# A change to a kernel

A Trainium2 kernel in raw Bass. Each change is traced through the code before it is run; then its result is given, and at the end why.

## The inputs

The reference program's inputs, by name, type and shape:

~~~text
L0_attn_hidden_states: float32 [4, 1024, 256]
L0_attn_Wq: float32 [256, 256]
L0_attn_bq: float32 [256]
L0_attn_Wk: float32 [256, 256]
L0_attn_bk: float32 [256]
L0_attn_Wv: float32 [256, 256]
L0_attn_bv: float32 [256]
L0_attn_Wo: float32 [256, 256]
L0_attn_bo: float32 [256]
L0_attn_emb_rel_k: float32 [1, 9, 16]
L0_attn_emb_rel_v: float32 [1, 9, 16]
L0_ffn_gate_w: float32 [256, 8]
L0_ffn_gate_b: float32 [8]
L0_ffn_w1: float32 [8, 256, 1024]
L0_ffn_w3: float32 [8, 256, 1024]
L0_ffn_w2: float32 [8, 1024, 256]
~~~

## The kernel

This version passes the check below. Parts that the changes do not touch are left out, as marked.

~~~python
import concourse.bass as bass
from concourse import mybir
from contextlib import ExitStack
F32 = mybir.dt.float32
BF16 = mybir.dt.bfloat16
F16 = mybir.dt.float16
ALU = mybir.AluOpType
ACT = mybir.ActivationFunctionType
AX = mybir.AxisListType
P = 128
NB, L, E = 4, 1024, 256
H, D = 16, 16
T = NB * L
NT = T // P
TB = L // P
KC = E // P
CH = 512
NC = T // CH
CT = CH // P
W = 4
NM = 2 * W + 1
HG = 4
NG = NB * H // HG
# ... lines 24 to 27 left out
X = 8
F = 1024
FC = F // P
TS = 2 * P
XE = E + 4
NS = 2 * T // TS + X - 1
N_ZERO = NS * TS // P // 6
# ... lines 35 to 40 left out
def after(eng, sem, value):
    if not (isinstance(value, int) and value <= 0):
        eng.wait_ge(sem, value)
def scratch(nc):
    def dram(name, shape, dt):
        return nc.dram_tensor(name, shape, dt, kind="Internal").ap()
    return dict(
# ... lines 48 to 51 left out
        vx=dram("vx_rows", [T, H * VW], F32),
        sq=dram("q_stack", [NB, H // HG, HG, ROWS, L], BF16),
        sk=dram("k_stack", [NB, H // HG, HG, ROWS, L], BF16),
        xs=dram("slot_rows", [NS * TS, XE], F32),
        moe=dram("expert_sums", [T + P, E], F32),
    )
def norm_and_project(nc, c, dr, x, Wq, bq, Wk, bk, Wv, bv, rel_k, gate_w, gate_b, band, dst, meta, spare, table, iota_e, slot_expert):
    with ExitStack() as ctx:
        def sb(name, shape, dt=F32):
            return ctx.enter_context(nc.sbuf_tensor("a_" + name, shape, dt))
# ... lines 62 to 70 left out
        relk = sb("relk", [P, NM])
        hmask = sb("hmask", [P, 8])
        rk = sb("rk", [P, NM, 8])
# ... lines 74 to 86 left out
        vx = sb("vx", [P, CT, H, VW])
# ... lines 88 to 104 left out
        RELW = NM * H
# ... lines 106 to 114 left out
        with nc.Block() as block:
            @block.sync
            def _(sp):
# ... lines 118 to 123 left out
                sp.dma_start(bvb[:], bv.rearrange("(o e) -> o e", o=1).broadcast_to([P, E])).then_inc(w_in, 16)
# ... lines 125 to 128 left out
                sp.dma_start(gb[:], gate_b.rearrange("(o e) -> o e", o=1).broadcast_to([P, X])).then_inc(w_in, 16)
                sp.wait_ge(const_ok, 1)
                for a in (dr["k"], dr["v"]):
                    for r in (0, W + T):
                        sp.dma_start(a[r:r + W, :], zpad[:]).then_inc(st_pad, 16)
                def put_xn(n):
                    sp.wait_ge(xn_ok, n + 1)
                    sp.dma_start(rows_view(dr["xn"])[n], xn[:]).then_inc(st_xn, 16)
                    if not isinstance(n, int) or n + 1 < NC:
                        sp.dma_start(xt[:], x_v[n + 1]).then_inc(x_in, 16)
                def put_part(n, b, u, p):
                    sp.wait_ge(part_ok[p], n + 1)
                    for a, (stack, (j0, j1, step)) in enumerate(((dr["sq"], Q_PLACES[p]), (dr["sk"], K_PLACES[p]))):
                        count = len(range(j0, j1, step))
                        for k in range(KC):
# ... lines 144 to 146 left out
                            sp.dma_start(rows[:, j0:j1:step, :], src.broadcast_to([P, count, CH])).then_inc(st_part[p], 16)
                def chunk(n, u, b):
# ... lines 149 to 151 left out
                    sp.dma_start(rows_view(dr["v"], W)[n], vrow[:]).then_inc(st_v, 16)
                    sp.dma_start(rows_view(dr["vx"])[n], vx[:].rearrange("p i h v -> p i (h v)")).then_inc(st_v, 16)
                    sp.wait_ge(krow_ok, n + 1)
                    sp.dma_start(rows_view(dr["q"])[n], qrow[:]).then_inc(st_rows, 16)
                    sp.dma_start(rows_view(dr["k"], W)[n], krow[:]).then_inc(st_rows, 16)
# ... lines 157 to 170 left out
            def _(pool):
# ... lines 172 to 184 left out
                nc.gpsimd.tensor_tensor(rk[:], relk[:].rearrange("p (m o) -> p m o", o=1).broadcast_to([P, NM, 8]),
                                        hmask[:].rearrange("p (o h) -> p o h", o=1).broadcast_to([P, NM, 8]),
                                        ALU.mult).then_inc(const_ok, 1)
            @block.vector
            def _(dve):
                def normed(n):
# ... lines 191 to 198 left out
                    nc.vector.tensor_tensor(mv[:, 0, :], st[:, :, 1], st[:, :, 4], ALU.add)
                    nc.vector.tensor_tensor(mv[:, 1, :], st[:, :, 1], st[:, :, 4], ALU.subtract)
                    link(nc.vector.tensor_tensor(mv[:, 2, :], st[:, :, 2], st[:, :, 5], ALU.add), 2)
                    nc.vector.tensor_scalar(mv[:, 0, :], mv[:, 0, :], 0.5, None, ALU.mult)
                    nc.vector.tensor_scalar(mv[:, 2, :], mv[:, 2, :], 1.0 / E, EPS, ALU.mult, ALU.add)
                    link(nc.vector.scalar_tensor_tensor(out=mv[:, 1, :], in0=mv[:, 1, :], scalar=0.25, in1=mv[:, 1, :],
                                                        op0=ALU.mult, op1=ALU.mult), 3)
                    nc.vector.tensor_tensor(std[:], mv[:, 1, :], mv[:, 2, :], ALU.add).then_inc(var_ok, 1)
                    dve.wait_ge(std_ok, n + 1)
                    link(nc.vector.reciprocal(rstd[:], std[:]), 4)
                    after(dve, tp_ok, n)
                    after(dve, st_xn, 16 * n)
# ... lines 211 to 214 left out
                def values(n):
                    dve.wait_ge(v_ok, n + 1)
                    after(dve, st_v, 32 * n)
                    for u in range(2):
                        src = pv[:, u, :].rearrange("p (i e) -> p i e", i=2)
                        b = bvb[:].rearrange("p (o e) -> p o e", o=1).broadcast_to([P, 2, E])
                        nc.vector.tensor_tensor(vrow[:, 2 * u:2 * u + 2, :], src, b, ALU.add)
                        for i in range(2):
                            last = nc.vector.tensor_tensor(
                                vx[:, 2 * u + i, :, 0:D], src[:, i, :].rearrange("p (h d) -> p h d", d=D),
                                bvb[:].rearrange("p (h d) -> p h d", d=D), ALU.add)
                    last.then_inc(v_out, 1)
                def relative(n):
                    dve.wait_ge(rel_ok, n + 1)
                    for i in range(CT):
                        o = (i % 2) * RG
                        nc.vector.tensor_tensor(logits[:, n * CT + i, :], pv[:, i // 2, o + RELW:o + RG], gb[:], ALU.add)
                        src = pv[:, i // 2, o:o + RELW].rearrange("p (c m h) -> p c m h", c=2, m=NM)
                        for k in range(KC):
                            last = nc.vector.tensor_tensor(
                                band[:, n * CT + i, :, k * 8:(k + 1) * 8], src[:, k, :, :],
                                c["edge"][:, n * CT + i, :].rearrange("p (m o) -> p m o", o=1).broadcast_to([P, NM, 8]),
                                ALU.add)
                    last.then_inc(rel_out, 1)
                def chunk(n, u, b):
# ... lines 240 to 243 left out
                    after(dve, part_ok[2], n)
# ... lines 245 to 247 left out
                    after(dve, st_part[2], 16 * 2 * KC * n)
# ... lines 249 to 254 left out
            def _(act):
# ... lines 256 to 263 left out
                def chunk(n, u, b):
                    more = not isinstance(n, int) or n + 1 < NC
                    if more:
                        root(n + 1)
                    act.wait_ge(qk_ok, n + 1)
                    after(act, rest_ok, n)
# ... lines 270 to 275 left out
                    after(act, st_part[0], 16 * 2 * KC * n)
                    nc.scalar.copy(part[0][:], qkT[:]).then_inc(part_ok[0], 1)
                    if more:
                        keep_normed(n + 1, 1 - u)
                    act.wait_ge(rows_ok, n + 1)
                    after(act, st_rows, 32 * n)
# ... lines 282 to 290 left out
                    after(act, part_ok[2], n)
                    after(act, st_part[1], 16 * 2 * KC * n)
# ... lines 293 to 300 left out
            def _(pe):
                def columns(n):
                    pe.wait_ge(xn_ok, n + 1)
                    after(pe, xnT_ok, n)
# ... lines 305 to 308 left out
                def chunk(n, u, b):
                    pe.wait_ge(xnT_ok, n + 1)
                    for a in range(2 * KC):
                        m = a % KC
                        if m == 0:
                            after(pe, (qrow_ok, krow_ok)[a // KC], n)
# ... lines 315 to 317 left out
                    last.then_inc(qk_ok, 1)
                    after(pe, rel_out, n)
                    for i in range(CT):
                        for k in range(KC):
                            last = nc.tensor.matmul(pv[:, i // 2, (i % 2) * E:(i % 2 + 1) * E], xnT[:, u, k, i * P:(i + 1) * P],
                                                    w["v"][:, k, :], start=(k == 0), stop=(k == KC - 1))
                    last.then_inc(v_ok, 1)
                    if not isinstance(n, int) or n + 1 < NC:
                        columns(n + 1)
                    pe.wait_ge(qkT_ok, n + 1)
                    for a in range(2):
                        for i in range(CT):
                            for k in range(KC):
                                o = (i % 2) * E + k * P
                                last = nc.tensor.transpose(pqk[:, 2 * a + i // 2, o:o + P],
                                                           qkT[:, a * KC + k, i * P:(i + 1) * P], c["ident"][:])
                    last.then_inc(rows_ok, 1)
                    pe.wait_ge(v_out, n + 1)
                    for i in range(CT):
                        for k in range(KC):
                            o = (i % 2) * RG + k * NM * 8
                            last = nc.tensor.matmul(pv[:, i // 2, o:o + NM * 8], qkT[:, k, i * P:(i + 1) * P],
                                                    rk[:].rearrange("p m h -> p (m h)"), start=True, stop=True)
                        o = (i % 2) * RG + RELW
                        for k in range(KC):
                            last = nc.tensor.matmul(pv[:, i // 2, o:o + X], xnT[:, u, k, i * P:(i + 1) * P], gw[:, k, :],
                                                    start=(k == 0), stop=(k == KC - 1))
                    last.then_inc(rel_ok, 1)
                columns(0)
                pe.wait_ge(w_in, 16 * N_LOAD)
                pe.wait_ge(const_ok, 7)
                chunks(pe, chunk)
# ... lines 350 to 356 stand in the diff
    X1 = TB * HG
    B1, B2, BP = 2, 3, 4
    with ExitStack() as ctx:
        def sb(name, shape, dt=F32):
            return ctx.enter_context(nc.sbuf_tensor("t_" + name, shape, dt))
        def ps(name, shape, dt=F32):
            return ctx.enter_context(nc.psum_tensor("t_" + name, shape, dt))
        def sem(name):
            return ctx.enter_context(nc.semaphore("t_" + name))
        def sems(name):
            return [sem(f"{name}{i}") for i in range(2)]
        q1 = sb("q1", [P, 2, HG, L], BF16)
        k1 = sb("k1", [P, 2, HG, L], BF16)
        q2 = sb("q2", [P, 2, HG, L], BF16)
        k2 = sb("k2", [P, 2, HG, L], BF16)
        vx = sb("vx", [P, 2, TB, HG * VW])
        pr = sb("pr", [P, BP, HG, CH])
        mx = sb("mx", [P, HG, TB])
        seen = sb("seen", [P, 2, L], BF16)
        mb = sb("mb", [P, HG, TB])
        mparts = sb("mparts", [P, 4, HG, TB], BF16)
        mt = sb("mt", [2 * HG * TB, P], BF16)
        ot = sb("ot", [P, CH])
        zero = sb("zero", [P, 1, XE])
# ... lines 381 to 387 stand in the diff
        mul_ok, sum_ok, band_ok, bmax_ok = sem("mul_ok"), sem("sum_ok"), sem("band_ok"), sem("bmax_ok")
        fold_ok = sem("fold_ok")
        s1 = ps("s1", [P, B1, L])
        s2 = ps("s2", [P, B2, CH])
        po = ps("po", [P, CH])
        in1, in2, vin, ones_ok = sems("in1_"), sems("in2_"), sems("vin"), sem("ones_ok")
        zeros_ok, wsum_ok, wsum_in = sem("zeros_ok"), sem("wsum_ok"), sems("wsum_in")
        s1_ok, mx_ok, chain, mparts_ok, mt_ps_ok, mt_ok, m_in = (
            sem("s1_ok"), sem("mx_ok"), sem("chain"), sem("mparts_ok"), sem("mt_ps_ok"), sem("mt_ok"), sem("m_in"))
        s2_ok, exp_ok, pv_ok, ot_ok, otT_ok, oa_ok = (
            sem("s2_ok"), sem("exp_ok"), sem("pv_ok"), sem("ot_ok"), sem("otT_ok"), sem("oa_ok"))
        sq = dr["sq"].rearrange("b g h r c -> (b g) r h c")
        sk = dr["sk"].rearrange("b g h r c -> (b g) r h c")
        vd = dr["vx"].rearrange("(b i p) (g v) -> b g p i v", p=P, i=TB, v=HG * VW)
        def turn(u, n):
            return (u * XS + n) % B2
        def freed(g, u, n):
            return g * XS + n - 2 + (1 if u == 0 and n < 2 else 0)
        def value_turn(k):
            half, i = k // TB, k % TB
            return half * TB * HG + max((12, 13, 14)[i] if i < 3 else 0, HG * (i + 1) + 2)
        def far_pieces(tile, half):
            a, b = max(tile * P - W, half * CH), min(tile * P + P + W, half * CH + CH)
            return [(a - half * CH, b - a, a - (tile * P - W))] if a < b else []
        def load_window(eng, t, u, came):
            eng.dma_start(qw[:, u, :], q_v[t]).then_inc(came[u], 16)
            eng.dma_start(kw[:, u, :], bass.AP(k_v[t].tensor, k_v[t].offset, [[E, P], [1, NM * E]])).then_inc(came[u], 16)
        q_v = dr["q"].rearrange("(n p) e -> n p e", p=P)
        k_v = dr["k"][0:T, :].rearrange("(n p) e -> n p e", p=P)
        with nc.Block() as block:
            @block.sync
            def _(sp):
                def load1(g, u):
                    for dst, src in ((q1, sq), (k1, sk)):
                        sp.dma_start(dst[0:ROWS, u], src[g]).then_inc(in1[u], 16)
                def load2(g, b, gg, u):
                    for dst, src in ((q2, sq), (k2, sk)):
                        sp.dma_start(dst[0:ROWS, u], src[g]).then_inc(in2[u], 16)
                    sp.dma_start(vx[:, u], vd[b, gg]).then_inc(vin[u], 16)
                def maximum(g, u):
                    sp.wait_ge(mt_ok, g + 1)
                    for j in range(MROWS):
                        sp.dma_start(q2[ROWS + j:ROWS + j + 1, u].rearrange("o h (i t) -> o (h i) t", t=P),
                                     mt[j * HG * TB:(j + 1) * HG * TB, :]).then_inc(m_in, 16)
                zeros = dr["xs"].rearrange("(z r p) e -> z p r e", p=P, r=6)
                load1(0, 0)
                load_window(sp, 0, 0, win_early)
# ... lines 435 to 462 stand in the diff
                step(10, 3, 0, 0)
                step(11, 3, 1, 1)
                step(12, 3, 2, 0)
                step(13, 3, 3, 1, more1=False)
                step(14, 0, 0, 0, more1=False, more2=False)
                sp.wait_ge(sums_out, 16)
            @block.gpsimd
            def _(pool):
                for u in range(2):
                    nc.gpsimd.memset(k2[ROWS:ROWS + MROWS, u], 1.0).then_inc(ones_ok, 1)
                pool.wait_ge(ones_ok, 2)
                nc.gpsimd.memset(zero[:], 0.0).then_inc(zero_ok, 1)
                pool.wait_ge(zero_ok, 1)
                nc.gpsimd.tensor_copy(zero[:, 0, E:E + 1], spare[:]).then_inc(zero_ok, 1)
                xn_v = dr["xn"].rearrange("(c i p) e -> c p i e", p=P, i=CT)
                def window_products(t, u, k, more=True):
                    if t < TB + 2:
                        pool.wait_ge(win_early[u], 32 * (k + 1))
                    else:
                        pool.wait_ge(win_in[u], 32 * (k + 1 - (TB + 2) // 2))
                    held = kw[:, u, :].rearrange("p (m e) -> p m e", m=NM)
                    nc.gpsimd.tensor_tensor(held, held, qw[:, u:u + 1, :].broadcast_to([P, NM, E]), ALU.mult).then_inc(mul_ok, 1)
                    terms = kw[:, u, :].rearrange("p (q d) -> p q d", d=D)
                    pool.wait_ge(mul_ok, t + 1)
                    for f in range(FOLDS):
                        w = D >> (f + 1)
                        if f < FOLDS - 1:
                            nc.gpsimd.tensor_tensor(terms[:, :, 0:w], terms[:, :, 0:w], terms[:, :, w:2 * w],
# ... lines 491 to 502 stand in the diff
                    nc.gpsimd.tensor_copy(xn[:, m % 2, :, E:XE], meta[:, m * CT:(m + 1) * CT, :]).then_inc(meta_ok, 1)
                def send(t):
                    m = t // CT
                    if t == 0:
                        pool.wait_ge(zero_out, 16 * N_ZERO)
                    if t % CT == 0:
                        if 1 < m + 1 < NC:
                            load_rows(m + 1)
                        pool.wait_ge(xn_in[m % 2], 16 * (m // 2 + 1))
                        pool.wait_ge(meta_ok, m + 1)
                    for k in range(2):
                        nc.gpsimd.indirect_dma_start(
                            out=dr["xs"], out_offset=bass.IndirectOffsetOnAxis(ap=dst[:, t, k:k + 1], axis=0),
                            in_=xn[:, m % 2, t % CT, :], in_offset=None).then_inc(sent[m % 2], 16)
                load_rows(0)
                load_rows(1)
                for t in range(NT):
                    window_products(t, t % 2, t // 2, more=TB <= t < NT - 2)
                    if t >= TB:
                        for r in range((t - TB) * NT // (NT - TB), (t - TB + 1) * NT // (NT - TB)):
                            send(r)
                for u in range(2):
                    pool.wait_ge(sent[u], 16 * NT)
            @block.tensor
            def _(pe):
                def pass1(g, u, n):
                    h, i, buf = n // TB, n % TB, n % B1
                    if n == 0:
                        after(pe, mt_ok, g)
                    after(pe, mx_ok, g * X1 + n - B1 + 1)
                    for half in range(2):
                        last = nc.tensor.matmul(s1[:, buf, half * CH:(half + 1) * CH], q1[0:ROWS, u, h, i * P:(i + 1) * P],
                                                k1[0:ROWS, u, h, half * CH:(half + 1) * CH], start=True, stop=True)
                    last.then_inc(s1_ok, 1)
                def pass2(g, u, n):
                    half, i, h, bank = n // (TB * HG), n // HG % TB, n % HG, turn(u, n)
                    after(pe, exp_ok, freed(g, u, n))
# ... lines 540 to 547 left out
                def values(g, u, k):
                    half, i = k // TB, k % TB
                    pe.wait_ge(exp_ok, g * XS + HG * (k + 1))
                    if i == 0:
                        after(pe, oa_ok, 2 * g + half)
                    for h in range(HG):
# ... lines 554 to 566 left out
                def group(g, u, k, more=True, carried=True):
# ... lines 568 to 570 left out
                    if more:
                        pe.wait_ge(in1[1 - u], 32 * (k + u))
                    done = 0
                    for n in range(XS):
                        pass2(g, u, n)
                        while more and done < min(X1, -(-X1 * (n + 1) // QUOTA)):
                            pass1(g + 1, 1 - u, done)
                            done += 1
                        if n == 2 and carried:
                            values(g - 1, 1 - u, 2 * TB - 1)
                        if n == 7 and carried:
                            output_rows(g - 1, 1)
                        if n == TB * HG + 7:
                            output_rows(g, 0)
                        for k in range(2 * TB - 1):
                            if n == value_turn(k):
                                values(g, u, k)
                        if n == XS - MLEAD and more:
                            maximum_rows(g + 1)
                pe.wait_ge(ones_ok, 2)
                pe.wait_ge(in1[0], 32)
                for n in range(X1):
                    pass1(0, 0, n)
                maximum_rows(0)
                group(0, 0, 1, carried=False)
                with pe.Fori(0, NG // 2 - 1) as r:
                    group(2 * r + 1, 1, r + 1)
                    group(2 * r + 2, 0, r + 2)
                group(NG - 1, 1, NG // 2, more=False)
                values(NG - 1, 1, 2 * TB - 1)
                output_rows(NG - 1, 1)
            @block.vector
            def _(dve):
# ... lines 604 to 618 stand in the diff
                        dve.wait_ge(chain, g * CHAIN + k)
                    g, u = NG // NB * b + v, v % 2
# ... lines 621 to 634 stand in the diff
                    link(nc.vector.tensor_scalar(mparts[:, 0], mb[:], -1.0, None, ALU.mult), 2)
                    link(nc.vector.scalar_tensor_tensor(out=mparts[:, 1], in0=mb[:], scalar=-1.0, in1=mparts[:, 0],
# ... lines 637 to 647 stand in the diff
                    for v in range(NG // NB):
                        maxima(b, v)
                dve.wait_ge(mparts_ok, NG)
                nc.vector.tensor_tensor(band[:], band[:], neg[:].rearrange("p n (o h) -> p n o h", o=1).broadcast_to(
                    [P, NT, NM, H]), ALU.add)
            @block.scalar
            def _(act):
                def copy_sums(g, half):
                    act.wait_ge(pv_ok, 2 * TB * g + TB * (half + 1))
                    nc.scalar.copy(ot[:], po[:]).then_inc(ot_ok, 1)
                oa_v = oa[:].rearrange("p (b s i) (g h) v -> p b s g i h v", i=CT, s=2, h=HG)
                def keep_rows(b, v, half):
                    act.wait_ge(otT_ok, 2 * (NG // NB * b + v) + half + 1)
                    nc.scalar.copy(oa_v[:, b, half, v],
                                   po[:].rearrange("p (i h v) -> p i h v", h=HG, v=VW)[:, :, :, 0:D + 1]).then_inc(oa_ok, 1)
                def keep_maximum(g):
                    act.wait_ge(mt_ps_ok, g + 1)
                    after(act, m_in, 16 * MROWS * g)
                    nc.scalar.copy(mt[:], s1[0:2 * HG * TB, 0, 0:P // 2].bitcast(BF16)).then_inc(mt_ok, 1)
                wsrc = [a[e].rearrange("(k p) f -> p k f", p=P) for a in (w1, w3) for e in range(X)]
                def load_weights(i):
                    act.dma_start(kw[:, i % 2, 0:KC * F].rearrange("p (k f) -> p k f", k=KC), wsrc[i]).then_inc(wsum_in[i % 2], 16)
                def sum_weights(i):
                    act.wait_ge(wsum_in[i % 2], 16 * (i // 2 + 1))
                    w = kw[:, i % 2, 0:KC * F]
                    nc.scalar.activation(w, w, ACT.Abs, accum_out=wsum[:, i:i + 1]).then_inc(wsum_ok, 1)
                    if i + 2 < 2 * X:
                        act.wait_ge(wsum_ok, i + 1)
                        load_weights(i + 2)
                def exps(b, v, before=None):
                    g, u = NG // NB * b + v, v % 2
                    for n in range(XS):
                        k = n // HG
                        act.wait_ge(s2_ok, g * XS + n + 1)
                        if n % HG == 0:
                            after(act, pv_ok, g * 2 * TB + k - BP + 1)
                        nc.scalar.activation(pr[:, k % BP, n % HG], s2[:, turn(u, n)], ACT.Exp).then_inc(exp_ok, 1)
# ... lines 685 to 688 left out
                        if n == TB * HG + 3:
                            copy_sums(g, 0)
                        if n == TB * HG + 8:
# ... lines 692 to 694 left out
                        if isinstance(b, int) and b == NB - 1:
                            if v == 0 and n == XS // 2:
                                act.wait_ge(sum_ok, NT)
# ... lines 698 to 714 left out
def route(nc, block, ctx, logits, logits_ok, psum, dst, meta, spare, table, iota_e, slot_expert):
    I32 = mybir.dt.int32
    def sb(name, shape, dt=F32):
        return ctx.enter_context(nc.sbuf_tensor("r_" + name, shape, dt))
# ... lines 719 to 751 left out
    def over_x(a):
        return a.rearrange("p (n o) -> p n o", o=1).broadcast_to([P, NT, X])
    def over_n(a):
        return a.rearrange("p (o e) -> p o e", o=1).broadcast_to([P, NT, X])
# ... lines 756 to 773 left out
    def _(dve):
# ... lines 775 to 782 left out
        for k, src in ((0, logits), (1, rest)):
            then(nc.vector.tensor_reduce(m[:, k, :], src[:], AX.X, ALU.max))
            then(nc.vector.tensor_tensor(eq[:], src[:], over_x(m[:, k, :]), ALU.is_equal))
            then(nc.vector.scalar_tensor_tensor(out=cand[:], in0=eq[:], scalar=-float(X), in1=over_n(iota_e[:]),
                                                op0=ALU.mult, op1=ALU.add))
            then(nc.vector.tensor_reduce(first[:, k, :], cand[:], AX.X, ALU.min))
            then(nc.vector.tensor_scalar_add(first[:, k, :], first[:, k, :], float(X)))
            then(nc.vector.tensor_tensor(hot[:, k], over_n(iota_e[:]), over_x(first[:, k, :]), ALU.is_equal))
            if k == 0:
                then(nc.vector.scalar_tensor_tensor(out=rest[:], in0=hot[:, 0], scalar=FAR, in1=logits[:],
                                                    op0=ALU.mult, op1=ALU.add))
        nc.vector.tensor_tensor(chosen[:], hot[:, 0], hot[:, 1], ALU.add).then_inc(chosen_ok, 1)
# ... lines 795 to 805 left out
        while step < NT:
            then(nc.vector.tensor_copy(scan[:, 1 - a, 0:step, :], scan[:, a, 0:step, :]))
            then(nc.vector.tensor_tensor(scan[:, 1 - a, step:, :], scan[:, a, step:, :], scan[:, a, 0:NT - step, :], ALU.add))
            a, step = 1 - a, 2 * step
        then(nc.vector.tensor_tensor(over[:], scan[:, a, NT - 1, :].rearrange("p (e o) -> p e o", o=1).broadcast_to([P, X, KMAX]),
                                     iota_k[:].rearrange("p (o k) -> p o k", o=1).broadcast_to([P, X, KMAX]), ALU.is_gt))
        then(nc.vector.tensor_reduce(slots[:], over[:], AX.X, ALU.add))
        then(nc.vector.tensor_copy(ends[:, 0, :], slots[:]))
        b, step = 0, 1
        while step < X:
            then(nc.vector.tensor_copy(ends[:, 1 - b, 0:step], ends[:, b, 0:step]))
            then(nc.vector.tensor_tensor(ends[:, 1 - b, step:], ends[:, b, step:], ends[:, b, 0:X - step], ALU.add))
# ... lines 818 to 821 left out
        then(nc.vector.tensor_tensor(place[:], place[:], pc.rearrange("p (n e) -> p n e", e=X), ALU.add))
        then(nc.vector.tensor_tensor(place[:], place[:], over_n(start[:]), ALU.add))
        for k in range(2):
            then(nc.vector.tensor_tensor(pick[:, k], hot[:, k], place[:], ALU.mult))
            then(nc.vector.tensor_reduce(where[:, k, :], pick[:, k], AX.X, ALU.add))
        then(nc.vector.tensor_tensor(past[:], iota_s[:].rearrange("p (s o) -> p s o", o=1).broadcast_to([P, NS, X]),
                                     ends[:, b, :].rearrange("p (o e) -> p o e", o=1).broadcast_to([P, NS, X]), ALU.is_ge))
        then(nc.vector.tensor_reduce(slot_expert[:], past[:], AX.X, ALU.add))
# ... lines 830 to 842 left out
def finish_and_experts(nc, c, dr, x, Wo, bo, rel_v, band, oa, w1, w3, w2, table, iota_e, slot_expert, wsum):
    with ExitStack() as ctx:
        def sb(name, shape, dt=F32):
            return ctx.enter_context(nc.sbuf_tensor("e_" + name, shape, dt))
# ... lines 847 to 871 left out
        xr = sb("xr", [P, 2, ST, XE])
# ... lines 873 to 883 left out
        py = ps("py", [P, ST, CH])
# ... lines 885 to 890 left out
        xs = dr["xs"].rearrange("(s i p) e -> s p i e", p=P, i=ST)
        M0 = P // H
        R1 = (NM - M0) * H
# ... lines 894 to 898 left out
        pick = sb("pick", [P, H, M0])
        hsel = sb("hsel", [P, H])
        rvm = sb("rvm", [P, 2, H, D])
        vs = sb("vs", [P, 2, NM, E])
        xt = sb("xt", [P, 2, E])
        xb = sb("xb", [P, 2, E])
        e = sb("e", [P, 2, NM * H])
        prod = sb("prod", [P, 2, NM, E])
        eT0 = sb("eT0", [P, 2, P])
        eT1 = sb("eT1", [R1, 2, P])
        es = sb("es", [P, H])
        z = sb("z", [P, H])
        rz = sb("rz", [P, H])
# ... lines 912 to 919 left out
        band_ok, e_ok, prod_ok, et_ps_ok, et_ok, rv_ok = (
            sem("band_ok"), sem("e_ok"), sem("prod_ok"), sem("et_ps_ok"), sem("et_ok"), sem("rv_ok"))
# ... lines 922 to 925 left out
        def windows(n):
            v = dr["v"][0:T, :].rearrange("(n p) e -> n p e", p=P)[n]
            return bass.AP(v.tensor, v.offset, [[E, P], [1, NM * E]])
# ... lines 929 to 947 left out
        with nc.Block() as block:
            @block.sync
            def _(sp):
# ... lines 951 to 955 left out
                def load_split(s, m):
                    after(sp, wl_ok, 2 * NPC * s - (NPC if m == 0 else 0))
# ... lines 958 to 969 left out
                sp.dma_start(bob[:], bo.rearrange("(o e) -> o e", o=1).broadcast_to([P, E])).then_inc(c_in, 16)
                for m in range(NM):
                    r = m % M0 * H
                    sp.dma_start(rv[r:r + H, m // M0, :], rel_v[0, m:m + 1, :].broadcast_to([H, D])).then_inc(c_in, 16)
# ... lines 974 to 978 left out
            def _(pool):
                def put(s, u, k):
# ... lines 981 to 984 left out
                    for i in range(ST):
                        if i > 0:
                            pool.wait_ge(y_out[u], 32 * k + 16 * i)
                        nc.gpsimd.indirect_dma_start(
                            out=dr["moe"], out_offset=bass.IndirectOffsetOnAxis(ap=token[:, u, i:i + 1], axis=0),
                            in_=y[:, u, i, :], in_offset=None, compute_op=ALU.add).then_inc(y_out[u], 16)
# ... lines 991 to 993 left out
                def products(t, u, k):
                    pool.wait_ge(v_in[u], 32 * (k + 1))
                    after(pool, res_ok, t - 1)
                    nc.gpsimd.tensor_tensor(xb[:, u, :], xt[:, u, :], bob[:], ALU.add)
                    after(pool, on_ok, t - 1)
                    nc.gpsimd.tensor_tensor(
                        prod[:, u].rearrange("p m (h d) -> p (m h) d", d=D),
                        vs[:, u].rearrange("p m (h d) -> p (m h) d", d=D),
                        e[:, u, :].rearrange("p (q o) -> p q o", o=1).broadcast_to([P, NM * H, D]),
# ... lines 1003 to 1018 left out
                nc.gpsimd.affine_select(out=pick[:], in_=pick[:], compare_op=ALU.not_equal, fill=1.0, base=0,
                                        pattern=[[-1, H], [-H, M0]], channel_multiplier=1).then_inc(set_ok, 1)
                pool.wait_ge(c_in, 16 * (2 + NM))
# ... lines 1022 to 1027 left out
            def _(pe):
                def columns(s, u, k):
                    pe.wait_ge(x_in[u], 16 * (k + 1))
                    after(pe, xl_ok, s)
# ... lines 1032 to 1035 left out
                def hidden(s, u, f):
                    before = f - PA if f >= PA else max(g for g in range(FC) if g % PA == f % PA) - FC
                    after(pe, h_ok, s * FC + before + 1)
# ... lines 1039 to 1044 left out
                def outputs(s, u, f):
                    pe.wait_ge(h_ok, s * FC + f + 1)
                    if f == 0:
                        after(pe, y_ok, s)
# ... lines 1049 to 1053 left out
                def exp_columns(t, j):
                    pe.wait_ge(e_ok, t + 1)
                    after(pe, ont_ok, t)
                    nc.tensor.transpose(pcol[:, 0, 0:P], e[:, j, 0:P], c["ident"][:])
                    nc.tensor.transpose(pcol[0:R1, 0, P:2 * P], e[:, j, P:P + R1], c["ident"][:]).then_inc(et_ps_ok, 1)
                def relative(t, j):
# ... lines 1060 to 1062 left out
                    after(pe, on_ok, t)
                    after(pe, res_ok, t)
# ... lines 1065 to 1073 left out
                def project(t, j):
                    if isinstance(t, int) and t == 0:
                        pe.wait_ge(c_in, 16 * (2 + NM))
# ... lines 1077 to 1080 left out
                def slot(s, u, k, tiles=True):
# ... lines 1082 to 1086 left out
                    for f in range(FC):
# ... lines 1088 to 1092 left out
                        elif not first:
# ... lines 1094 to 1108 left out
            def _(act):
# ... lines 1110 to 1112 left out
                def split_high(s, u, m, piece):
                    if piece == 0:
                        act.wait_ge(ws_in[m], 16 * (s + 1))
                    w = F // 2
                    k, cols = piece // 2, slice(piece % 2 * w, (piece % 2 + 1) * w)
                    nc.scalar.activation(wh[:, u, m, k, cols], ws[:, m, k, cols], ACT.Copy,
                                         scale=up[:, m, bass.ds(s, 1)]).then_inc(wh_ok, 1)
                def keep_outputs(s, u, k):
                    act.wait_ge(y_ps, s + 1)
                    act.wait_ge(gate_ok, s + 1)
                    after(act, y_out[u], 32 * k)
# ... lines 1124 to 1126 left out
                def take_exps(t, u):
                    after(act, on_ok, t - 1)
                    nc.scalar.copy(e[:, u], band[:, t].rearrange("p m h -> p (m h)")).then_inc(e_ok, 1)
# ... lines 1130 to 1136 left out
                def slot(s, u, k, tiles=True):
                    first, final = isinstance(s, int) and s == 0, isinstance(s, int) and s == NS - 1
                    if first:
                        nc.scalar.activation(band[:].rearrange("p n m h -> p (n m h)"),
                                             band[:].rearrange("p n m h -> p (n m h)"), ACT.Exp).then_inc(band_ok, 1)
                        act.wait_ge(band_ok, 1)
# ... lines 1143 to 1146 left out
                    for f in range(FC):
                        act.wait_ge(a_ok, s * FC + f + 1)
                        after(act, h_ok, s * FC + f - 1)
# ... lines 1150 to 1165 left out
            def _(dve):
# ... lines 1167 to 1171 left out
                def totals(t, j):
                    dve.wait_ge(e_ok, t + 1)
                    link(nc.vector.tensor_reduce(es[:], e[:, j, :].rearrange("p (m h) -> p h m", h=H), AX.X, ALU.add))
                    linked(t, 1)
                    link(nc.vector.tensor_tensor(z[:], es[:], oa[:, t, :, D], ALU.add))
                    linked(t, 2)
                    link(nc.vector.reciprocal(rz[:], z[:]))
                def window_sum(t, j, part):
                    dve.wait_ge(prod_ok, t + 1)
                    cols = slice(part * P, (part + 1) * P)
                    link(nc.vector.tensor_reduce(o1[:, cols], prod[:, j, :, cols].rearrange("p m e -> p e m"), AX.X, ALU.add))
                def rows(t, j):
                    linked(t, 5)
                    link(nc.vector.tensor_tensor(o2[:].rearrange("p (h d) -> p h d", d=D), o1[:].rearrange("p (h d) -> p h d", d=D),
                                                 oa[:, t, :, 0:D], ALU.add))
                    dve.wait_ge(rv_ok, t + 1)
                    after(dve, att_ok, t)
                    linked(t, 6)
                    link(nc.vector.tensor_tensor(o3[:], o2[:], prow[:, 0, :], ALU.add))
                    linked(t, 7)
                    after(dve, on_ps_ok, t - 1)
                    nc.vector.tensor_tensor(on[:, j, :].rearrange("p (h d) -> p h d", d=D),
                                            o3[:].rearrange("p (h d) -> p h d", d=D),
                                            rz[:].rearrange("p (h o) -> p h o", o=1).broadcast_to([P, H, D]),
                                            ALU.mult).then_inc(on_ok, 1)
                def result(t, j):
                    dve.wait_ge(att_ok, t + 1)
                    nc.vector.tensor_tensor(res[:, t, :], prow[:, 1, :], xb[:, j, :], ALU.add).then_inc(res_ok, 1)
# ... lines 1200 to 1203 left out
                def split_low(s, u, m, piece):
                    dve.wait_ge(wh_ok, 2 * NPC * s + NPC * m + piece + 1)
                    w = F // 2
                    k, cols = piece // 2, slice(piece % 2 * w, (piece % 2 + 1) * w)
                    nc.vector.scalar_tensor_tensor(out=wl[:, u, m, k, cols], in0=ws[:, m, k, cols], scalar=up[:, m, bass.ds(s, 1)],
                                                   in1=wh[:, u, m, k, cols], op0=ALU.mult, op1=ALU.subtract).then_inc(wl_ok, 1)
                def rows_of(s, u, k):
                    dve.wait_ge(x_in[u], 16 * (k + 1))
                    after(dve, y_out[u], 32 * k)
# ... lines 1213 to 1218 left out
                    nc.vector.tensor_tensor(gate[:, u], share[:, u], xr[:, u, :, E + 1], ALU.add).then_inc(gate_ok, 1)
# ... lines 1220 to 1241 left out
                then(nc.vector.tensor_reduce(wmax[:], px[0:2 * X, 0, 0:P], AX.X, ALU.max))
# ... lines 1243 to 1245 left out
                then(nc.vector.tensor_tensor(slot_is[:], iota_e[:].rearrange("p (o e) -> p o e", o=1).broadcast_to([P, NS, X]),
                                             slot_expert[:].rearrange("p (s o) -> p s o", o=1).broadcast_to([P, NS, X]),
                                             ALU.is_equal))
                for m in range(2):
                    then(nc.vector.tensor_tensor(picked[:], slot_is[:],
                                                 bound[:, m:m + 1, :].broadcast_to([P, NS, X]), ALU.mult))
                    then(nc.vector.tensor_reduce(slot_bound[:, m, :], picked[:], AX.X, ALU.add))
# ... lines 1253 to 1260 left out
                nc.vector.tensor_reduce(hsel[:], pick[:], AX.X, ALU.add).then_inc(chain, 1)
                dve.wait_ge(chain, 1)
                dve.wait_ge(c_in, 16 * (2 + NM))
                for k, rows_in in ((0, P), (1, R1)):
                    last = nc.vector.tensor_tensor(
                        rvm[0:rows_in, k], rv[0:rows_in, k, :].rearrange("p (o d) -> p o d", o=1).broadcast_to([rows_in, H, D]),
                        hsel[0:rows_in, :].rearrange("p (h o) -> p h o", o=1).broadcast_to([rows_in, H, D]), ALU.mult)
                last.then_inc(chain, 1)
                slots(dve, slot)
def combine(nc, dr, res, out):
    with ExitStack() as ctx:
        def sb(name, shape, dt=F32):
            return ctx.enter_context(nc.sbuf_tensor("c_" + name, shape, dt))
# ... lines 1274 to 1278 left out
        y_v = dr["moe"][0:T, :].rearrange("(n i p) e -> n p i e", p=P, i=CT)
        out_v = out.rearrange("(n i p) e -> n p i e", p=P, i=CT)
        with nc.Block() as block:
# ... lines 1282 to 1286 left out
            def _(dve):
                for n in range(NC):
                    dve.wait_ge(y_in[n], 16)
                    nc.vector.tensor_tensor(o[:, n], y[:, n], res[:, n * CT:(n + 1) * CT, :], ALU.add).then_inc(o_ok, 1)
# ... lines 1291 to 1296 left out
def constants(nc, c):
    with ExitStack() as ctx:
        made = ctx.enter_context(nc.semaphore("const_made"))
        with nc.Block() as block:
            @block.gpsimd
            def _(pool):
# ... lines 1303 to 1322 left out
                then(nc.gpsimd.affine_select(out=first, in_=first, compare_op=ALU.is_ge, fill=FAR, base=-W,
                                             pattern=[[0, NB], [1, NM]], channel_multiplier=1))
                then(nc.gpsimd.affine_select(out=final, in_=final, compare_op=ALU.is_ge, fill=FAR, base=P - 1 + W,
                                             pattern=[[0, NB], [-1, NM]], channel_multiplier=-1))
def build(nc, x, Wq, bq, Wk, bk, Wv, bv, Wo, bo, rel_k, rel_v, gate_w, gate_b, w1, w3, w2, out, stages=9):
    with ExitStack() as ctx:
        def sb(name, shape, dt=F32):
            return ctx.enter_context(nc.sbuf_tensor(name, shape, dt))
        c = dict(ident=sb("ident", [P, P]), ident16=sb("ident16", [P, P], BF16), far=sb("far", [P, BW], BF16),
                 hide=sb("hide", [P, HIDE], BF16),
                 edge=sb("edge", [P, NT, NM]))
# ... lines 1334 to 1336 left out
        dr = scratch(nc)
        band = sb("band", [P, NT, NM, H])
        neg = sb("neg", [P, NT, H])
        oa = sb("oa", [P, NT, H, D + 1])
# ... lines 1341 to 1348 left out
        with ExitStack() as early:
            def sb_early(name, shape, dt=F32):
                return early.enter_context(nc.sbuf_tensor(name, shape, dt))
            bmax = sb_early("bmax", [P, NT, H])
            norm_and_project(nc, c, dr, x, Wq, bq, Wk, bk, Wv, bv, rel_k, gate_w, gate_b, band, dst, meta, spare, table, iota_e, slot_expert)
            if stages < 2: return
            if stages == 2: return
            attention(nc, c, dr, band, bmax, neg, oa, dst, meta, spare, w1, w3, wsum)
            if stages < 4: return
        finish_and_experts(nc, c, dr, x, Wo, bo, rel_v, band, oa, w1, w3, w2, table, iota_e, slot_expert, wsum)
        combine(nc, dr, oa[:].rearrange("p n h v -> p n (h v)")[:, :, 0:E], out)
# ... lines 1360 to 1376 left out
~~~

## The check

Each version is built for the chip and then run in the instruction-level simulator with its race detector on. The run must end, and the outputs must be finite and agree with the reference within bounds. A version can fail by a data race, a semaphore race, a deadlock, NaN or inf, wrong values, a read of memory that it has not written, or a refusal by the build. The simulator fills memory that was never written with NaN and refuses most reads of bytes that still belong to an earlier tile.

## Change 1, to the kernel above

~~~diff
--- before.py
+++ after.py
@@ -350,7 +350,7 @@
             route(nc, block, ctx, logits, rel_out, pT, dst, meta, spare, table, iota_e, slot_expert)
 def attention(nc, c, dr, band, bmax, neg, oa, dst, meta, spare, w1, w3, wsum):
     XS = 2 * TB * HG
-    PIECES, FOLDS = 2, 4
+    FOLDS = 4
     HF = XS // X
     MLEAD = 9
     QUOTA = 52
@@ -381,7 +381,7 @@
         xn = sb("xn", [P, 2, CT, XE])
         qw = sb("qw", [P, 2, E])
         kw = sb("kw", [P, 2, NM * E])
-        dot = sb("dot", [P, 2, NM * H])
+        dot = sb("dot", [P, NM * H])
         xn_in, sent, zero_ok, zero_out = sems("xn_in"), sems("sent"), sem("zero_ok"), sem("zero_out")
         sums_out, meta_ok = sem("sums_out"), sem("meta_ok")
         win_early, win_in = sems("win_early"), sems("win_in")
@@ -435,28 +435,28 @@
                 load_window(sp, 1, 1, win_early)
                 load2(0, 0, 0, 0)
                 load1(1, 1)
-                sp.wait_ge(zero_ok, 2)
                 for t in range(2, TB + 2):
                     sp.wait_ge(sum_ok, t - 1)
                     load_window(sp, t, t % 2, win_early)
-                    for z in range((t - 2) * N_ZERO // TB, (t - 1) * N_ZERO // TB):
-                        sp.dma_start(zeros[z], zero[:].broadcast_to([P, 6, XE])).then_inc(zero_out, 16)
-                sums = dr["moe"].rearrange("(n p) e -> p n e", p=P)
-                sp.dma_start(sums, zero[:, :, 0:E].broadcast_to([P, NT + 1, E])).then_inc(sums_out, 16)
                 maximum(0, 0)
                 load2(1, 0, 1, 1)
                 def step(g, b2, g2, u, more1=True, more2=True):
+                    maximum(g + 1, 1 - u)
                     if more1:
                         sp.wait_ge(s1_ok, X1 * (g + 2))
                         load1(g + 3, 1 - u)
-                    maximum(g + 1, 1 - u)
                     if more2:
                         sp.wait_ge(pv_ok, 2 * TB * (g + 1))
                         load2(g + 2, b2, g2, u)
                 sp.wait_ge(s1_ok, X1)
                 load1(2, 0)
+                sp.wait_ge(zero_ok, 2)
+                for z in range(N_ZERO):
+                    sp.dma_start(zeros[z], zero[:].broadcast_to([P, 6, XE])).then_inc(zero_out, 16)
                 step(0, 0, 2, 0)
                 step(1, 0, 3, 1)
+                sums = dr["moe"].rearrange("(n p) e -> p n e", p=P)
+                sp.dma_start(sums, zero[:, :, 0:E].broadcast_to([P, NT + 1, E])).then_inc(sums_out, 16)
                 with sp.Fori(0, NB - 2) as r:
                     for v in range(4):
                         step(4 * r + 2 + v, r + 1, v, v % 2)
@@ -491,12 +491,14 @@
                                                     ALU.add).then_inc(fold_ok, 1)
                             pool.wait_ge(fold_ok, (FOLDS - 1) * t + f + 1)
                         else:
-                            after(pool, band_ok, t - 1)
-                            nc.gpsimd.tensor_tensor(dot[:, u, :].rearrange("p (q o) -> p q o", o=1), terms[:, :, 0:w],
+                            nc.gpsimd.tensor_tensor(dot[:].rearrange("p (q o) -> p q o", o=1), terms[:, :, 0:w],
                                                     terms[:, :, w:2 * w], ALU.add).then_inc(sum_ok, 1)
+                    pool.wait_ge(sum_ok, t + 1)
+                    scores = band[:, t, :, :].rearrange("p m h -> p (m h)")
+                    nc.gpsimd.tensor_tensor(scores, scores, dot[:], ALU.add).then_inc(band_ok, 1)
                     if more:
-                        pool.wait_ge(sum_ok, t + 1)
                         load_window(pool, t + 2, u, win_in)
+                    pool.wait_ge(band_ok, t + 1)
                 def load_rows(m):
                     after(pool, sent[m % 2], 2 * CT * 16 * (m // 2))
                     pool.dma_start(xn[:, m % 2, :, 0:E], xn_v[m]).then_inc(xn_in[m % 2], 16)
@@ -604,15 +606,10 @@
                 CHAIN = 3
                 bmax_v = bmax[:].rearrange("p (b i) (g h) -> p b g h i", i=TB, h=HG)
                 neg_v = neg[:].rearrange("p (b i) (g h) -> p b g h i", i=TB, h=HG)
-                def window(t, u, piece):
-                    if piece == 0:
-                        dve.wait_ge(sum_ok, t + 1)
-                        scores = band[:, t, :, :].rearrange("p m h -> p (m h)")
-                        nc.vector.tensor_tensor(scores, scores, dot[:, u, :], ALU.add).then_inc(band_ok, 1)
-                    else:
-                        dve.wait_ge(band_ok, t + 1)
-                        nc.vector.tensor_reduce(bmax[:, t, :], band[:, t, :, :].rearrange("p m h -> p h m"),
-                                                AX.X, ALU.max).then_inc(bmax_ok, 1)
+                def window(t):
+                    dve.wait_ge(band_ok, t + 1)
+                    nc.vector.tensor_reduce(bmax[:, t, :], band[:, t, :, :].rearrange("p m h -> p h m"),
+                                            AX.X, ALU.max).then_inc(bmax_ok, 1)
                 def maxima(b, v):
                     def link(ins, k):
                         ins.then_inc(chain, 1)
@@ -621,14 +618,15 @@
                     g0, more = isinstance(b, int) and g == 0, not isinstance(b, int) or b < NB - 1
                     for n in range(X1):
                         h, i, buf = n // TB, n % TB, n % B1
-                        if g0 and n % HG >= HG - PIECES:
-                            window(n // HG, n // HG % 2, n % HG - (HG - PIECES))
-                        elif more and not g0 and n in range(8, 8 + 2 * PIECES, 2):
-                            window(TB * (b + 1) + 2 * v, 0, (n - 8) // 2)
+                        if more and not g0 and n == 8:
+                            window(TB * (b + 1) + 2 * v)
                         dve.wait_ge(s1_ok, g * X1 + n + 1)
                         nc.vector.tensor_tensor_reduce(
                             out=seen[:, buf, :], in0=s1[:, buf, :], in1=c["hide"][:, (TB - 1 - i) * P:(TB - 1 - i) * P + L],
                             scale=1.0, scalar=LOW, op0=ALU.add, op1=ALU.max, accum_out=mx[:, h, i:i + 1]).then_inc(mx_ok, 1)
+                    if g0:
+                        for t in range(TB):
+                            window(t)
                     dve.wait_ge(mx_ok, (g + 1) * X1)
                     dve.wait_ge(bmax_ok, TB * (b + 1))
                     link(nc.vector.tensor_tensor(mb[:], mx[:], bmax_v[:, b, v], ALU.max), 1)
@@ -637,11 +635,9 @@
                                                         op0=ALU.mult, op1=ALU.subtract), 3)
                     nc.vector.tensor_tensor(neg_v[:, b, v], mparts[:, 0], mparts[:, 1], ALU.add).then_inc(mparts_ok, 1)
                     if g0:
-                        for piece in range(PIECES):
-                            window(TB, 0, piece)
+                        window(TB)
                     if more:
-                        for piece in range(PIECES):
-                            window(TB * (b + 1) + 2 * v + 1, 1, piece)
+                        window(TB * (b + 1) + 2 * v + 1)
                 nc.vector.memset(mparts[:], 0.0).then_inc(zeros_ok, 1)
                 dve.wait_ge(zeros_ok, 1)
                 for b in range(NB):
~~~

### Trace

1. The hunks in order.
- Constants: `PIECES` goes, `FOLDS = 4` stays.
- `dot` changes from `[P, 2, NM * H]` to `[P, NM * H]`.
- SP: the `zeros` DMAs (semaphore `zero_out`) move behind `load1(2, 0)`, and the `sums` DMA (`sums_out`) moves behind `step(1, ...)`. `wait_ge(zero_ok, 2)` moves with the zeros. In `step`, `maximum(g + 1, 1 - u)` now precedes the `s1_ok` wait and `load1(g + 3, 1 - u)`.
- Pool: the add of `dot` into `band[:, t]` is now done here. It increments `band_ok`, with waits on `sum_ok` and `band_ok` for every t.
- DVE: `window(t)` only waits on `band_ok` and reduces into `bmax`.
- DVE: for g0 the windows 0..7 run after the n loop, and for other groups with `more` true one window runs at n == 8.
- DVE: the trailing windows become single calls.

2. `dot` and the new Pool add. The fold writes `dot[:].rearrange("p (q o) -> p q o", o=1)`, of shape [128,144,1]. The terms are NM*E/D = 9*256/16 = 144 groups of one, so the shapes agree. The add takes `scores`, [128, 9*16] = [128,144], and `dot[:]`, [128,144], all F32 in SBUF. The Trainium skill bars GpSimd from PSUM, and no PSUM operand is here, so the operands' memory is legal.

3. Is `dot` read before its fold has landed? The add follows `pool.wait_ge(sum_ok, t + 1)`, and window t's last fold is increment t+1 of `sum_ok`. At t=0 the wait is 1, at t=31 it is 32. The Trainium skill's GPSIMD page says consecutive Pool instructions are no barrier and that a wait on the producer's semaphore is. That wait is present.

4. Can window t+1 overwrite the single `dot` while window t's add still reads it? The removed `after(pool, band_ok, t - 1)` served two buffers. Each call now ends with `pool.wait_ge(band_ok, t + 1)`, which the add of window t meets as increment t+1. The next fold is issued after it, so one buffer is enough.

5. `kw` reuse. `load_window(pool, t + 2, u, win_in)` still follows the `sum_ok` wait, which now runs unconditionally. The add reads `dot`, not `kw`. The SP loads wait `sum_ok >= t - 1`, so t=2 waits for window 0 and t=9 for window 7. ACT reuses `kw` for weights after `sum_ok >= NT`, when every fold has finished. Slot counts: t=9 has k=4 and waits `win_early[1]` 160 = 5 loads of 32; t=10 has k=5 and waits `win_in[0]` 32*(6-5) = 32. Both match.

6. `band` across engines. Only Pool adds `dot` into `band[:, t]` in this block. DVE reads it in `window(t)` after `dve.wait_ge(band_ok, t + 1)`. The final in-place `nc.vector.tensor_tensor(band[:], band[:], neg...)` has to follow all 32 adds. DVE waited for `band_ok` 32 in `window(31)`, earlier in its own stream. Its own reduces of `band` must also be done before that write: `dve.wait_ge(bmax_ok, TB * (b + 1))` at b=3 demands 32, which is all of them. Ordered.

7. Window coverage on DVE. Group 0: windows 0..7 after the loop, then window(8), then window(TB*1+0+1) = 9. v=1: n==8 gives 10, the tail 11. v=2: 12 and 13. v=3: 14 and 15. b=1: 16..23; b=2: 24..31; b=3 has `more` false and adds none. Every t occurs once in ascending order. The `bmax_ok` waits are 8, 16, 24, 32, and before b=1 the issued count is 10+2+2+2 = 16. Counts and indices close. `window` no longer selects a `dot` slot, so parity is immaterial.

8. Could `band_ok` waits be met by different increments? All increments come from Pool, and each is waited for before the next is issued, so value t+1 means windows 0..t. A second waiter on DVE changes nothing.

9. Deadlock through the moved zero DMAs. Pool's `send(0)` waits `zero_out` 16*N_ZERO. It is called at t=8, since range(0, 32//24) = {0}. SP issues the zeros only after `maximum(0, 0)` has seen `mt_ok` 1 and `s1_ok` X1.
   - `mt_ok` 1 needs `mparts_ok` from DVE's group 0, which needs `bmax_ok` 8 and so Pool windows 0..7. For these Pool makes no send, and SP supplies their loads before `maximum(0, 0)`.
   - DVE increments `mparts_ok` before `window(8)` and `window(9)`. `window(9)` needs Pool past `send(0)`, but nothing on SP's path to the zeros waits on that; `load2(1, 0, 1, 1)` has no wait and X1 increments of `s1_ok` belong to group 0.
   So the zeros are issued while DVE may still be waiting, and the chain ends.

10. Does SP's sum loop need Pool to pass window 8? Its last wait is `sum_ok >= 8`, window 7. No circularity. The `zero_ok` wait of 2 is met by Pool's memset and copy before its windows.

11. The zero DMAs: all N_ZERO must land before any scatter into `xs`, and the wait for the full count is unchanged, with `zero_out` fed only by these. The `sums` source follows `zero_ok` in SP's stream, and `sp.wait_ge(sums_out, 16)` still closes the block before the expert stage accumulates into `moe`. `zero` is not written after `zero_ok` 2.

12. The reordered `step`. `maximum(g + 1, 1 - u)` waits `mt_ok >= g + 2`, produced from `maximum_rows(g + 1)` in PE group g at n = XS - 9 = 55. Does PE need `load1(g + 3)` before that? Group g waits only for q1 and k1 of group g+1 among the `load1` loads, loaded by step g-2 or the prologue (`load1(1, 1)`, `load1(2, 0)`). `load1(g + 3)` is wanted at the start of group g+2. Example g=0: group 0 uses `load1(1, 1)`; at n=55 rows for group 1 go out; SP writes them and issues `load1(3, 1)`; group 2 waits `in1[1]` 32*(2+0) = 64 = two loads of slot 1. Middle trip g=6: `load1(9, 1)`, first wanted by group 8. Last: step 12 issues `load1(15, 1)`, wanted by group 14; steps 13 and 14 skip it. No cycle.

13. Slot safety in `step`. `load1(g + 3)` overwrites slot 1-u only after `s1_ok >= X1*(g + 2)`, when all of group g+1's pass1 matmuls are done. `maximum` writes rows of `q2[1 - u]` after `mt_ok` g+2. That comes behind all of group g-1's pass2 in PE order, and step g-1 already waited `pv_ok >= 2*TB*g` before loading the slot. The move only delays `load1`. Also `m_in` sees the same sequence of increments.

14. `s1` flow with the late g0 windows: the n loop depends only on `s1_ok` and `mx_ok`, and PE needs only `mx_ok`. Windows placed after it hold nobody until `mparts`, whose producers were traced in step 9. Storage only shrinks. Some ACT and PE lines are left out.

15. Weighing: no fault is found in ordering, counts, shapes or legality. The riskiest new access is the single `dot` rewritten by the next window's fold, closed by `pool.wait_ge(band_ok, t + 1)`; the next is the late zero DMAs, closed by the chain in step 9. The forecast is that the version passes.

Verdict before the run: it passes the check (chance of passing: 90 in 100).

### Result

The version passed the check. It also gave the right result on a Trainium2 chip.

## Why change 1 passed

A near version deadlocked:

~~~text
DeadlockException: Deadlock detected!
simulate(): machine quiescent with 64 timeline(s) still parked — deadlock:
  core 0 I-2471: parked on SemWait { wait: SyncWait { sync_type: semaphore, id: 171, ant_name: Some("t_mt_ok"), wait_mode: sem_ge_imm, wait_value: Some(2), wait_reg: None }, receive_overhead_ns: 0 }
  core 0 I-2922: parked on SemWait { wait: SyncWait { sync_type: semaphore, id: 143, ant_name: Some("t_zero_out"), wait_mode: sem_ge_imm, wait_value: Some(208), wait_reg: None }, receive_overhead_ns: 8 }
[cut]
~~~

From that version to this one (the hunks that bear on the fault; 6 others are left out):

~~~diff
--- before.py
+++ after.py
@@ -452,9 +452,7 @@
                 load1(2, 0)
                 sp.wait_ge(zero_ok, 2)
-                for z in range(N_ZERO // 2):
+                for z in range(N_ZERO):
                     sp.dma_start(zeros[z], zero[:].broadcast_to([P, 6, XE])).then_inc(zero_out, 16)
                 step(0, 0, 2, 0)
-                for z in range(N_ZERO // 2, N_ZERO):
-                    sp.dma_start(zeros[z], zero[:].broadcast_to([P, 6, XE])).then_inc(zero_out, 16)
                 step(1, 0, 3, 1)
                 sums = dr["moe"].rearrange("(n p) e -> p n e", p=P)
~~~

The change could most easily have broken at Pool's `pool.wait_ge(zero_out, 16 * N_ZERO)` in `send(0)`. NS is 39, so N_ZERO is 78 // 6 = 13 and the wait is for 208, the value in the message. What keeps it right is `for z in range(N_ZERO):` standing before `step(0, 0, 2, 0)`.

The near version issued N_ZERO // 2 = 6 DMAs, 96 counts, and the other 7 after `step(0, 0, 2, 0)`. That step calls `maximum(1, 1)`, which waits for `mt_ok` 2: the other wait printed. That count comes from group 1's maxima. DVE reaches them only after the trailing call of group 0's maxima, window 9, which waits for Pool's window 9: for `sum_ok` 10 in the kernel before the change, for `band_ok` 10 after it. Which form the near version has stands in the hunks left out; the ring is the same with either. Pool makes window 9's products only after `send(0)`, called at t = 8. So SP, Pool and DVE wait in a ring. The two printed waits pin SP and Pool; DVE's place in the ring is read from the code, since the message is cut.

In the passing version SP waits only for `sum_ok` up to 8, `mt_ok` 1, `s1_ok` X1 and `zero_ok` 2 before all 13 DMAs, and none of these needs window 9. The rule comes from the code: on one queue, whatever feeds a wait must be issued ahead of any wait that depends on its release.

The trace in hindsight. The forecast was right. Step 9 decided it: it follows `send(0)` at t = 8, sees that `window(9)` needs Pool past it, and shows that `mt_ok` 1 and `s1_ok` X1, on SP's path to the zeros, do not; step 10 clears that path's `sum_ok` 8 and `zero_ok` 2. It does not name `maximum(1, 1)`, the wait that the zeros must precede. Step 15 ranks the single `dot` above this place; the near version's run shows the ring at the zeros.

Step 12's "Group g waits only for q1 and k1 of group g+1" rests partly on left-out lines at the head of `group`. The pass settles for the simulator that group g does not need `load1(g + 3)` before `maximum_rows(g + 1)`, and the chip run gave the right result.

To carry over. When a batch of DMAs is moved or split around waits on one queue, compare the full count that its consumer demands with what is issued before the next wait, and follow that wait back to see whether it needs the consumer.
